# A change to a kernel

A Trainium2 kernel in raw Bass. Each change is traced through the code before it is run; then its result is given, and at the end why.

## The inputs

From the reference program:

~~~python
kernel_name = 'mk_seq_preln_d1_jaxref_r4_a7e169'
~~~

The reference program's inputs, by name, type and shape:

~~~text
L0_attn_x: float32 [4, 512, 512]
L0_attn_w_qkv: float32 [512, 1536]
L0_attn_w_out: float32 [512, 512]
L0_attn_ln_scale: float32 [32]
L0_attn_ln_bias: float32 [32]
L0_ffn_gate_weight: float32 [16, 512]
L0_ffn_expert_bias: float32 [16]
L0_ffn_gate_proj: float32 [16, 256, 512]
L0_ffn_up_proj: float32 [16, 256, 512]
L0_ffn_down_proj: float32 [16, 512, 256]
L0_ffn_shared_gate: float32 [256, 512]
L0_ffn_shared_up: float32 [256, 512]
L0_ffn_shared_down: float32 [512, 256]
~~~

## The kernel

This version passes the check below. Parts that the changes do not touch are left out, as marked.

~~~python
from contextlib import ExitStack
import numpy as np
import concourse.bass as bass
from concourse import mybir
F32 = mybir.dt.float32
F16 = mybir.dt.float16
I32 = mybir.dt.int32
ALU = mybir.AluOpType
ACT = mybir.ActivationFunctionType
AX_X = mybir.AxisListType.X
P = 128
B, N, E = 4, 512, 512
H, D = 16, 32
HG = P // D
NG = H // HG
T = B * N
MB = N // P
EC = E // P
NX, TOPK, NGR, GTOP = 16, 4, 4, 2
GSZ = NX // NGR
FF = 256
FC = FF // P
ROUTE_SCALE = 2.5
EPS = 1e-5
# ... lines 25 to 61 stand in the diff
    t = np.arange(N, dtype=np.float32)[:, None] * inv[None, :]
# ... lines 63 to 72 left out
    c["tie16"] = np.tile((e[None, :] < e[:, None]).reshape(1, NX * NX), (P, 1))
# ... lines 74 to 85 stand in the diff
    with ctx:
# ... lines 87 to 97 stand in the diff
            "p (j h n) -> p j h n", j=2, h=2)
# ... lines 99 to 112 left out
        C = {k: sb("c_" + k, [P, v.shape[1]]) for k, v in cst.items()}
        ident = C["ident"][:]
        ident16 = sb("ident16", [P, P], F16)
        ln_s, ln_b = sb("ln_s", [P, 1]), sb("ln_b", [P, 1])
        eps = sb("eps", [P, 1])
# ... lines 118 to 146 stand in the diff
        sd = sa("sd", [P, MB])
        logit = sa("logit", [P, MB * NX])
# ... lines 149 to 179 stand in the diff
        oct16 = lambda bk: bk[:].bitcast(F16).rearrange("p (c n) -> p c n", c=8)
        consts_in, wqkv_in, wout_in, experts_in = map(sem, ("consts_in", "wqkv_in", "wout_in", "experts_in"))
        stage_in = [sem("stage_in0"), sem("stage_in1")]
        halves_out = [sem("halves_out0"), sem("halves_out1")]
        hi_done, lo_done, xhi_done, xn16_ready, up_used = map(sem, (
            "hi_done", "lo_done", "xhi_done", "xn16_ready", "up_used"))
        xin_in, xres_in, x1_out, xn2_out = map(sem, ("xin_in", "xres_in", "x1_out", "xn2_out"))
# ... lines 187 to 189 left out
        rope_parts, centred, squares, hvar, hstd, qkn_ready = map(sem, (
            "rope_parts", "centred", "squares", "hvar", "hstd", "qkn_ready"))
        v_sb, qkT_ps, qkT_sb = sem("v_sb"), sem("qkT_ps"), sem("qkT_sb")
        qk_lo, norm_known, logits_sb = map(sem, ("qk_lo", "norm_known", "logits_sb"))
        p4_done = [sem("p4_done_even"), sem("p4_done_odd")]
# ... lines 195 to 211 stand in the diff
        fin_out = [sem("fin_out0"), sem("fin_out1")]
# ... lines 213 to 228 stand in the diff
            sp.dma_start(C["ident"][:], cst["ident"]).then_inc(ident_in, 16)
            sp.dma_start(wqkv, w_qkv).then_inc(wqkv_in, 16)
            for k, v in cst.items():
                if k != "ident":
                    sp.dma_start(C[k][:], v).then_inc(consts_in, 16)
# ... lines 234 to 240 left out
            sp.dma_start(xres[:], x[0]).then_inc(xres_in, 16)
# ... lines 242 to 248 stand in the diff
                    sp.wait_ge(lo_done, 2 * (n - 1))
# ... lines 250 to 256 left out
            def load_expert(e):
# ... lines 258 to 272 stand in the diff
            for b in range(B):
                sp.wait_ge(xT_ps, MB * (b + 1))
                sp.dma_start(xin[:], x[min(b + 1, B - 1)]).then_inc(xin_in, 16)
# ... lines 276 to 278 left out
                if b == 2:
                    for j in range(2):
# ... lines 281 to 288 stand in the diff
                    sp.wait_ge(xT_ps, MB * (B + 1))
                    sp.wait_ge(xn2_out, 16)
                    for t in range(2):
# ... lines 292 to 298 stand in the diff
            def load_residual(t):
                sp.dma_start(x1r[:, t.par], x1_dram[bass.ds(t.at(), 1)].rearrange("m p e -> p (m e)")
                             ).then_inc(x1r_in[t.par], 16)
            def store_result(t):
                sp.wait_ge(y_sb, t.at(1))
# ... lines 304 to 324 stand in the diff
            sp.wait_ge(xn2_out, 16 * B)
            for t in range(2):
                load_down(Tile(None, t))
# ... lines 328 to 336 stand in the diff
                sp.wait_ge(halves_out[j], 16 * (NX + 1))
            for t in range(1 + APART, TB + 1):
                shared_step(Tile(None, t))
                if t - 1 - APART < SPLIT:
# ... lines 341 to 353 stand in the diff
            def transposed_rows(b, src, ready, m, done, copied):
# ... lines 355 to 357 left out
                for c in range(EC):
                    mm = pe.transpose(quad(bank[4 + m % 2])[:, c], src[:, m, c * P:c * P + P], ident)
# ... lines 360 to 377 left out
            def logits(b, m):
                pe.wait_ge(x2T_sb, b * MB + (m + 1))
                for c in range(EC):
                    mm = pe.matmul(bank[3][:, m * NX:m * NX + NX], x2T[:, m % 2, c, :], gwT[:, c, :],
# ... lines 382 to 384 left out
            def places(b, bk=bank[4]):
                pe.wait_ge(sel_ready, b + 1)
                for m in range(MB):
                    o = bk[:, m * NX:m * NX + NX]
# ... lines 389 to 401 stand in the diff
                pe.wait_ge(wqkv_in, 16)
# ... lines 403 to 421 left out
                for i in range(NG * MB + 1):
# ... lines 423 to 435 left out
                    if i:
# ... lines 437 to 439 left out
                        for n in range(2):
                            for j in range(HG):
# ... lines 442 to 445 left out
                                mm = pe.matmul(bank[6 + n][r, P * kb:N], w, s_p4[:, (i - 1) % 2, j, 0:N - P * kb],
                                               start=(kb == 0), stop=(kb == MB - 1), skip_group_check=True)
                        mm.then_inc(pv_done, 1)
# ... lines 449 to 456 stand in the diff
                    pe.wait_ge(att_done, b * NG + (g + 1))
                    for m in range(MB):
                        mm = pe.matmul(bank[m][:], attT[:, g, m * P:m * P + P], wout[:, g, :],
# ... lines 460 to 472 left out
            for m in range(MB):
                transposed_rows(B - 1, xn2, xn2_ready, m, x2T_ps, x2T_sb)
                if m:
                    logits(B - 1, m - 1)
# ... lines 477 to 490 stand in the diff
                for c in chunks:
                    for xh, wh in ((0, 0), (0, 1), (1, 0)):
                        w = gu[:, 0, wh, c, :] if e is None else gu[:, bass.ds(e, 1), wh, c, :]
                        mm = pe.matmul(bank[2 + k][:], xgT[:, k, xh * EC + c, :], w,
# ... lines 495 to 515 left out
            def step(t):
                if t.is_(TB):
                    pe.wait_ge(ids_ready, 1)
                    pe.wait_ge(experts_in, 16 * (NX + 1))
                e = None if t.shared() else pe.value_load(expert_id[0:1, bass.ds(t.at(-TB), 1)], min_val=0, max_val=NX)
                pe.wait_ge(gT_sb, t.at(1))
                if not t.below(2):
                    pe.wait_ge(h_ready, t.at(-1))
                gate_up(t, e, range(EC - 1))
                if not t.is_(0):
                    hidden_T(t.plus(-1))
                gate_up(t, e, range(EC - 1, EC)).then_inc(gu_ps, 1)
                if not t.is_(NT - 1):
                    gather_T(t.plus(1))
                if not t.is_(0):
                    down(t.plus(-1))
# ... lines 532 to 550 stand in the diff
            hidden_T(Tile(None, NT - 1))
            down(Tile(None, NT - 1))
        @block.scalar
        def _(act):
# ... lines 555 to 593 left out
                act.activation(xnT[:, :, m * P:m * P + P], quad(bank[4 + m % 2]), ACT.Copy).then_inc(xT_sb, 1)
# ... lines 595 to 602 stand in the diff
                    if before is not None and m == MB - 1:
# ... lines 604 to 641 left out
                act.wait_ge(var2, b + 1)
# ... lines 643 to 648 stand in the diff
            deviation(1)
# ... lines 650 to 672 left out
            def step(t):
                k = t.par
                if not t.is_(0):
                    copy_hidden(t.plus(-1))
                act.wait_ge(gu_ps, t.at(1))
                if not t.below(2):
                    act.wait_ge(up_used, t.at(-1))
                act.activation(sg[:, k], bank[2 + k][:, 0:FF], ACT.Silu, scale=1.0 / (XS * WS)).then_inc(silu_done, 1)
                if not t.is_(NT - 1):
                    copy_T(t.plus(1))
# ... lines 683 to 687 left out
        def _(pool):
# ... lines 689 to 786 stand in the diff
            per_head = lambda a: a.unsqueeze(2).to_broadcast([P, 2 * H, D])
# ... lines 788 to 815 left out
            def ranks(dst, n, tie):
# ... lines 817 to 823 left out
                dve.drain()
# ... lines 825 to 831 stand in the diff
                pr = fl(bi[:]).rearrange("p (g two) -> p g two", two=2)
# ... lines 833 to 865 left out
            def choice_weights(b):
# ... lines 867 to 872 left out
                dve.reciprocal(tmp4[:, 0:MB], tmp4[:, 0:MB])
# ... lines 874 to 881 stand in the diff
                dve.drain()
            def chosen(dst, val):
                c1 = cmp1[:, 0:MB * TOPK * NX].rearrange("p (m k e) -> p m k e", m=MB, k=TOPK)
                dve.tensor_tensor(c1, oh, val, ALU.mult)
                dve.drain()
                dve.tensor_reduce(dst, c1, AX_X, ALU.add)
# ... lines 888 to 920 stand in the diff
                    norm_stats(m, xin, var1 if m == MB - 1 else None)
# ... lines 922 to 943 left out
            def sequence(b, before):
# ... lines 945 to 975 left out
                for i in range(NG * MB):
# ... lines 977 to 987 left out
                    if before is not None:
# ... lines 989 to 998 left out
                        elif i == 6:
# ... lines 1000 to 1015 stand in the diff
                    dve.tensor_tensor(xres[:, m, :], xres[:, m, :], bank[m][:], ALU.add).then_inc(x1_ready, 1)
# ... lines 1017 to 1030 left out
# ... lines 1031 to 1037 stand in the diff
                sequence(r + 1, r)
            group_sums(B - 1)
# ... lines 1040 to 1051 stand in the diff
                big = oh4[:, 0:NX * NX]
                dve.tensor_tensor(big.rearrange("p (e f) -> p e f", e=NX), nt.unsqueeze(1).to_broadcast([P, NX, NX]),
                                  C["tie16"][:].rearrange("p (e f) -> p e f", e=NX), ALU.mult)
# ... lines 1055 to 1086 stand in the diff
# ... lines 1087 to 1091 left out
                elif t == 2:
                    choice_weights(b)
# ... lines 1094 to 1109 stand in the diff
                dve.wait_ge(silu_done, t.at(1))
                dve.tensor_tensor(h, sg[:, k], bank[2 + k][:, FF:2 * FF], ALU.mult).then_inc(up_used, 1)
# ... lines 1112 to 1117 left out
                back = 1.0 / (XS * WS * WS)
# ... lines 1119 to 1126 stand in the diff
                dve.tensor_scalar(h16[:, k, 0], h, hsc[:, k, 2:3], None, ALU.mult)
                dve.drain()
                dve.scalar_tensor_tensor(out=h16[:, k, 1], in0=h, scalar=hsc[:, k, 2:3], in1=h16[:, k, 0],
                                         op0=ALU.mult, op1=ALU.subtract).then_inc(h_ready, 1)
            def output(t):
                k = t.par
                if t.shared():
# ... lines 1134 to 1137 left out
                    dve.scalar_tensor_tensor(out=yy[:, k], in0=bank[5 + k][:], scalar=hsc[:, k, 3:4], in1=x1r[:, k],
                                             op0=ALU.mult, op1=ALU.add).then_inc(y_sb, 1)
                    return
# ... lines 1141 to 1147 stand in the diff
                hidden(t)
                if not t.is_(0):
                    output(t.plus(-1))
# ... lines 1151 to 1158 left out
    up = np.concatenate([a["ffn_shared_up"][None], a["ffn_up_proj"]])
# ... lines 1160 to 1183 left out
~~~

## The check

Each version is built for the chip and then run in the instruction-level simulator with its race detector on. The run must end, and the outputs must be finite and agree with the reference within bounds. A version can fail by a data race, a semaphore race, a deadlock, NaN or inf, wrong values, a read of memory that it has not written, or a refusal by the build. The simulator fills memory that was never written with NaN and refuses most reads of bytes that still belong to an earlier tile.

## Change 1, to the kernel above

~~~diff
--- before.py
+++ after.py
@@ -25,37 +25,38 @@
 TB = T // P
 RT = T * TOPK // P + NX
 NT = TB + RT
-WC = 32
-XW = E + WC
+XW = E + 2
+CAPR = T + P
+XROWS = NX * CAPR + NX * P
 XS, WS = 1024.0, 256.0
 QS = 64.0
 HMAX = 4096.0
 NC6 = EC + FC
 HC = NC6 // 2
 PIECE = HC * E // 2
-JB = T // P
-NCOL = NX * JB
-CH = NCOL // P
+NCOL = 2 * P
 NEG = 1.0e30
 class Tile:
     def __init__(self, r, lo):
-        self.r, self.lo, self.par = r, lo, lo % 2
+        self.r, self.lo, self.par, self.quarter = r, lo, lo % 2, lo % 4
     def at(self, d=0):
-        return self.lo + d if self.r is None else self.r * 2 + (self.lo + d)
+        return self.lo + d if self.r is None else self.r * 4 + (self.lo + d)
     def plus(self, d):
         return Tile(self.r, self.lo + d)
     def uses(self, d=0):
-        return self.lo // 2 + 1 + d if self.r is None else self.r + (self.lo // 2 + 1 + d)
+        return self.lo // 2 + 1 + d if self.r is None else self.r * 2 + (self.lo // 2 + 1 + d)
+    def rounds(self):
+        return self.lo // 4 + 1 if self.r is None else self.r + (self.lo // 4 + 1)
     def is_(self, n):
         return self.r is None and self.lo == n
     def below(self, n):
         return self.r is None and self.lo < n
     def shared(self):
         return self.lo < TB
-def tile_pairs(eng, lo, hi, step):
-    with eng.Fori(0, (hi - lo) // 2) as r:
-        step(Tile(r, lo))
-        step(Tile(r, lo + 1))
+def tile_fours(eng, lo, hi, step):
+    with eng.Fori(0, (hi - lo) // 4) as r:
+        for k in range(4):
+            step(Tile(r, lo + k))
 def constants():
     c = {}
     inv = (1.0 / np.float32(10000.0) ** (np.arange(0, D, 2, dtype=np.float32) / np.float32(D))).astype(np.float32)
@@ -74,12 +75,12 @@
     g = np.arange(NGR)
     c["tie4"] = np.tile((g[None, :] < g[:, None]).reshape(1, NGR * NGR), (P, 1))
     c["iota"] = np.tile(np.arange(NCOL)[None, :], (P, 1))
-    col = np.arange(NCOL).reshape(CH, P).T
-    c["col_piece"] = col % JB
-    c["col_onehot"] = (col // JB)[:, :, None] == e[None, None, :]
-    c["col_id"] = np.repeat((col // JB + 1)[:, :, None], P, 2)
-    c["token"] = np.arange(1, T + 1).reshape(TB, P).T
-    c["free_row"] = (T + 1 + np.arange(P))[:, None]
+    c["token"] = np.arange(T).reshape(TB, P).T
+    c["free_row"] = (T + np.arange(P))[:, None]
+    c["lane"] = np.arange(P)[:, None]
+    c["region"] = np.tile(e[None, :] * CAPR, (P, 1))
+    r = np.arange(RT)
+    c["others"] = np.tile(((r + 1) // 2 * 16)[None, :], (P, 1))
     return {k: np.ascontiguousarray(v.reshape(P, -1).astype(np.float32)) for k, v in c.items()}
 def build(nc, x, w_qkv, w_out, ln_scale, ln_bias, gate_w, expert_bias, w_experts, cst, out):
     ctx = ExitStack()
@@ -87,11 +88,12 @@
         sb = lambda n, s, d=F32: ctx.enter_context(nc.sbuf_tensor(n, s, d))
         sem = lambda n: ctx.enter_context(nc.semaphore(n))
         x1_dram = nc.dram_tensor("x1_scratch", [TB, P, E], F32, kind="Internal").ap()
-        xn_dram = nc.dram_tensor("xn_scratch", [T + P, XW], I32, kind="Internal").ap()
+        xn_dram = nc.dram_tensor("xn_scratch", [T, E], I32, kind="Internal").ap()
+        xs_dram = nc.dram_tensor("xs_scratch", [XROWS, XW], I32, kind="Internal").ap()
         w16_dram = nc.dram_tensor("w16_scratch", [(NX + 1) * P, 2, NC6, E], F16, kind="Internal").ap()
         EW = EC * 2 * FF
         arena = sb("arena", [P, (NX + 1) * EW])
-        EARLY = 5
+        EARLY = 4
         SPLIT = 3
         stage = arena[:, EARLY * EW:EARLY * EW + 2 * HC * E].rearrange("p (j n) -> p j n", j=2)
         halves = arena[:, EARLY * EW + 2 * HC * E:EARLY * EW + 4 * HC * E].bitcast(F16).rearrange(
@@ -118,29 +120,30 @@
         ones = sb("ones", [P, P])
         gwT = sb("gwT", [P, EC, NX])
         ebias = sb("ebias", [P, NX])
-        wrow = sb("wrow", [P, MB, WC])
-        slot_tab = sb("slot_tab", [P, CH, P])
         seen = sb("seen", [P, MB + 1, NX])
-        row_id = sb("row_id", [P, RT], I32)
+        row_off = sb("row_off", [P, RT], I32)
         expert_id = sb("expert_id", [P, RT], I32)
+        others_in = sb("others_in", [P, RT], I32)
+        spare = sb("spare", [P, XW])
+        zero = sb("zero", [P, 1], I32)
+        spare_idx = sb("spare_idx", [P, NX], I32)
         oh4 = sb("oh4", [P, MB * TOPK * NX])
         tmp4 = sb("tmp4", [P, MB])
-        tile_hot = sb("tile_hot", [P, CH, RT])
-        d16, d16i, d2 = sb("d16", [P, 2, NX]), sb("d16i", [P, 2, NX], I32), sb("d2", [P, 3, CH])
-        free = sb("free", [P, RT])
+        d16, d16i = sb("d16", [P, 3, NX]), sb("d16i", [P, 2, NX], I32)
+        ended = sb("ended", [P, 3, RT])
         att = ExitStack()
         sa = lambda n, s, d=F32: att.enter_context(nc.sbuf_tensor(n, s, d))
         xin = sa("xin", [P, MB, E])
         vtok = sa("vtok", [P, MB, E])
         qkn = sa("qkn", [P, 2 * E])
+        sa("gap", [P, 160])
         s_p4 = sa("s_p4", [P, 2, HG, N])
         t1, t2 = s_sq[:, 0:2, :].rearrange("p j n -> p (j n)"), s_sq[:, 2:4, :].rearrange("p j n -> p (j n)")
         xn2 = s_p4[:, 0]
         qk32 = s_p4[:, 1, 2:4, :]
         x2T = s_p4[:, 1, 0:2, :].rearrange("p j (c n) -> p j c n", c=EC)
-        ra = sa("ra", [P, MB * TOPK, P], F16)
-        rb = sa("rb", [P, MB * TOPK, NCOL], F16)
-        cmp = rb[:].rearrange("p i n -> p (i n)").bitcast(F32)
+        xrow = sa("xrow", [P, MB, XW])
+        cmp = sa("cmp", [P, 2 * MB * NX * NX])
         cmp1, cmp2 = cmp[:, 0:MB * NX * NX], cmp[:, MB * NX * NX:2 * MB * NX * NX]
         st = sa("st", [P, MB, 6])
         mv = sa("mv", [P, MB, 2])
@@ -149,31 +152,29 @@
         first = sa("first", [P, 3, MB])
         hs = sa("hs", [P, 3, 2 * H])
         rec = qkn[:, 0:N]
-        xn16 = vtok[:].rearrange("p m e -> p (m e)").bitcast(F16).rearrange("p (m h e) -> p m h e", m=MB, h=2)
+        xn16 = xrow[:, :, 0:E].bitcast(F16).rearrange("p m (h e) -> p m h e", h=2)
         attT = xnT
         sc, bi, mb, rank, ws = (sa(n, [P, MB, NX]) for n in ("sc", "bi", "mb", "rank", "ws"))
         sel = sa("sel", [P, MB, NX])
         gp = sa("gp", [P, 8, MB * NGR * 2])
         ek = sa("ek", [P, MB, TOPK])
-        ki = sa("ki", [P, 3, MB * TOPK], I32)
+        place_id = sa("place_id", [P, MB, TOPK], I32)
         kf = sa("kf", [P, 2, MB * TOPK])
-        tok4 = sa("tok4", [P, MB])
+        w4 = sa("w4", [P, MB, TOPK])
         att.close()
         moe = ExitStack()
         sm = lambda n, s, d=F32: moe.enter_context(nc.sbuf_tensor(n, s, d))
-        xg = sm("xg", [P, 2, XW], I32)
-        hT = sm("hT", [P, 2, 2 * FC, P], F16)
+        xg = sm("xg", [P, 4, XW])
         x1r = sm("x1r", [P, 2, E])
         wd = sm("wd", [P, 2, 2, FC, E], F16)
         xgT = sm("xgT", [P, 2, 2 * EC, P], F16)
+        hT = sm("hT", [P, 2, 2 * FC, P], F16)
         sg = sm("sg", [P, 2, FF])
         hh = sm("hh", [P, 2, FF])
         h16 = sm("h16", [P, 2, 2, FF], F16)
         hsc = sm("hsc", [P, 2, 4])
         yy = sm("yy", [P, 2, E])
-        gidx = sm("gidx", [P, 2], I32)
-        sidx = sm("sidx", [P, 2], I32)
-        wr = sm("wr", [P, 2])
+        sidx = sm("sidx", [P, 4], I32)
         moe.close()
         bank = [ctx.enter_context(nc.psum_tensor(f"bank{i}", [P, 512], F32)) for i in range(8)]
         quad = lambda bk: bk[:].rearrange("p (c n) -> p c n", c=4)
@@ -195,17 +196,15 @@
         scores_ps, sq_done, p4_masked, pv_done, att_done = map(sem, (
             "scores_ps", "sq_done", "p4_masked", "pv_done", "att_done"))
         proj_ps, x1_ready, var2, std2, xn2_ready = map(sem, ("proj_ps", "x1_ready", "var2", "std2", "xn2_ready"))
-        x2T_ps, x2T_sb, logits_ps, scores_sig, sel_ready, pos_ps, ab_ready, tab_ps = map(sem, (
-            "x2T_ps", "x2T_sb", "logits_ps", "scores_sig", "sel_ready", "pos_ps", "ab_ready", "tab_ps"))
-        count_ps, tiles_known, ids_ps, ids_ready = map(sem, (
-            "count_ps", "tiles_known", "ids_ps", "ids_ready"))
-        weights_ready, weights_out, zeros_out, weights_here = map(sem, (
-            "weights_ready", "weights_out", "zeros_out", "weights_here"))
+        x2T_ps, x2T_sb, logits_ps, scores_sig, sel_ready, pos_ps = map(sem, (
+            "x2T_ps", "x2T_sb", "logits_ps", "scores_sig", "sel_ready", "pos_ps"))
+        count_ps, ids_ready, zeros_out = map(sem, ("count_ps", "ids_ready", "zeros_out"))
+        places_ready, tails, scattered, spare_ready, spare_out = map(sem, (
+            "places_ready", "tails", "scattered", "spare_ready", "spare_out"))
         numbers = sem("numbers")
-        xg_in = [sem("xg_in0"), sem("xg_in1")]
-        rows_in = [sem("rows_in0"), sem("rows_in1")]
+        rows_in = [sem("rows_in0"), sem("rows_in1"), sem("rows_in2"), sem("rows_in3")]
         wd_in = [sem("wd_in0"), sem("wd_in1")]
-        added = sem("added")
+        added = [sem("added_even"), sem("added_odd")]
         gT_ps, gT_sb, gu_ps, silu_done, h_ready, hT_ps, hT_sb, y_ps, y_sb = map(sem, (
             "gT_ps", "gT_sb", "gu_ps", "silu_done", "h_ready", "hT_ps", "hT_sb", "y_ps", "y_sb"))
         x1r_in = [sem("x1r_in0"), sem("x1r_in1")]
@@ -213,16 +212,15 @@
         ident_in = sem("ident_in")
         NCST = len(cst) - 1 + 6
         block = ctx.enter_context(nc.Block())
-        FIRST = 11
         def all_tiles(eng, step, routing):
-            for t in range(FIRST):
+            for t in range(TB):
                 step(Tile(None, t))
                 routing(t)
-            tile_pairs(eng, FIRST, TB - 1, step)
-            for t in range(TB - 1, TB + 3):
+            for t in range(TB, TB + 4):
                 step(Tile(None, t))
-            tile_pairs(eng, TB + 3, NT - 1, step)
-            step(Tile(None, NT - 1))
+            tile_fours(eng, TB + 4, NT - 4, step)
+            for t in range(NT - 4, NT):
+                step(Tile(None, t))
         @block.sync
         def _(sp):
             sp.dma_start(xin[:], x[0]).then_inc(xin_in, 16)
@@ -242,7 +240,6 @@
             sp.dma_start(wout, w_out).then_inc(wout_in, 16)
             sp.wait_ge(memset_done, 1)
             zeros = s_p4[:, 0, 0:2, :].rearrange("p j n -> p (j n)")
-            sp.dma_start(xn_dram[T:T + P, :], zeros[:, 0:XW].bitcast(I32)).then_inc(weights_out, 16)
             sp.dma_start(out[T:T + P, :], zeros[:, 0:E]).then_inc(zeros_out, 16)
             def load_half(n):
                 if n >= 2:
@@ -258,15 +255,19 @@
                 sp.dma_start(gu[:, bass.ds(e, 1)].rearrange("p a h c n -> p (a h) (c n)"),
                              w16_dram[bass.ds(e * P, P), :, 0:EC, :].rearrange("p h c n -> p h (c n)")
                              ).then_inc(experts_in, 16)
-            def store_weights(b):
-                sp.wait_ge(weights_ready, b + 1)
-                sp.dma_start(xn_dram[N * b:N * b + N, E:XW].rearrange("(m p) e -> p m e", p=P),
-                             wrow[:].bitcast(I32)).then_inc(weights_out, 16)
             def load_rows(t):
-                k = t.par
-                if not t.below(2):
-                    sp.wait_ge(gT_ps, t.at(-1))
-                sp.dma_start(xg[:, k, 0:E], xn_dram[bass.ds(t.at() * P, P), 0:E]).then_inc(rows_in[k], 16)
+                q = t.quarter
+                if not t.below(4) and t.below(TB + 4):
+                    sp.wait_ge(gT_ps, t.at(-3))
+                if t.shared():
+                    sp.dma_start(xg[:, q, 0:E].bitcast(I32), xn_dram[t.at() * P:t.at() * P + P, :]).then_inc(rows_in[q], 16)
+                    return
+                at = sp.value_load(row_off[0:1, bass.ds(t.at(-TB), 1)], min_val=0, max_val=XROWS - P)
+                if t.below(TB + 4):
+                    sp.wait_ge(h_ready, t.at(-3))
+                else:
+                    sp.wait_ge(numbers, t.at(-1 - TB))
+                sp.dma_start(xg[:, q].bitcast(I32), xs_dram[bass.ds(at, P), :]).then_inc(rows_in[q], 16)
             NH = 2 * (NX + 1)
             load_half(0)
             load_half(1)
@@ -281,8 +282,11 @@
                         sp.wait_ge(halves_out[j], 16 * EARLY)
                     for e in range(EARLY):
                         load_expert(e)
-                if b:
-                    store_weights(b - 1)
+                if b == 0:
+                    sp.wait_ge(spare_ready, 1)
+                    for j in range(NX):
+                        at = NX * CAPR + j * P
+                        sp.dma_start(xs_dram[at:at + P, :], spare[:].bitcast(I32)).then_inc(spare_out, 16)
                 sp.wait_ge(x1_ready, MB * (b + 1))
                 sp.dma_start(x1_dram[MB * b:MB * b + MB].rearrange("m p e -> p m e"), xres[:]).then_inc(x1_out, 16)
                 if b == B - 1:
@@ -292,7 +296,7 @@
                         load_rows(Tile(None, t))
                 sp.wait_ge(xn16_ready, b + 1)
                 sp.dma_start(xn_dram[N * b:N * b + N, 0:E].rearrange("(m p) e -> p m e", p=P),
-                             xn16.rearrange("p m h e -> p m (h e)").bitcast(I32)).then_inc(xn2_out, 16)
+                             xrow[:, :, 0:E].bitcast(I32)).then_inc(xn2_out, 16)
                 if b + 1 < B:
                     sp.wait_ge(x1_out, 16 * (b + 1))
                     sp.dma_start(xres[:], x[b + 1]).then_inc(xres_in, 16)
@@ -304,21 +308,18 @@
                 sp.dma_start(out[bass.ds(t.at() * P, P), :], yy[:, t.par]).then_inc(fin_out[t.par], 16)
             def load_down(t):
                 k = t.par
+                e = 0 if t.shared() else sp.value_load(expert_id[0:1, bass.ds(t.at(-TB), 1)], min_val=0, max_val=NX)
                 if not t.below(2):
                     sp.wait_ge(y_ps, t.at(-1))
-                e = 0 if t.shared() else sp.value_load(expert_id[0:1, bass.ds(t.at(-TB), 1)], min_val=0, max_val=NX)
                 sp.dma_start(wd[:, k].rearrange("p h c n -> p h (c n)"),
                              w16_dram[bass.ds(e * P, P), :, EC:NC6, :].rearrange("p h c n -> p h (c n)")
                              ).then_inc(wd_in[k], 16)
             def shared_step(t):
-                if t.r is not None or t.lo < TB - 2:
+                if t.below(TB - 2):
                     load_rows(t.plus(2))
                 if not t.below(3):
                     store_result(t.plus(-3))
                     load_residual(t.plus(-1))
-            def shared_and_expert(t):
-                shared_step(t)
-                load_expert(t.at(EARLY + SPLIT - 1))
             sp.wait_ge(proj_ps, MB * B)
             sp.wait_ge(xT_sb, MB * (B + 1))
             sp.wait_ge(x1_out, 16 * B)
@@ -328,9 +329,9 @@
                 load_residual(Tile(None, t))
             shared_step(Tile(None, 0))
             APART = NX - EARLY - SPLIT
-            for t in (1, 2):
-                shared_and_expert(Tile(None, t))
-            tile_pairs(sp, 3, 1 + APART, shared_and_expert)
+            for t in range(1, 1 + APART):
+                shared_step(Tile(None, t))
+                load_expert(t + EARLY + SPLIT - 1)
             for n in range(NH - 2, NH):
                 store_half(n)
             for j in range(2):
@@ -341,13 +342,23 @@
                     load_expert(EARLY + t - 1 - APART)
                 elif t - 1 - APART == SPLIT:
                     load_expert(NX)
-                    store_weights(B - 1)
+            def routed_step(t):
+                if not t.is_(NT - 2) and not t.is_(NT - 1):
+                    load_rows(t.plus(2))
+                load_down(t)
             sp.wait_ge(ids_ready, 1)
-            load_down(Tile(None, TB))
+            sp.wait_ge(spare_out, 16 * NX)
+            sp.wait_ge(scattered, 16 * (B * MB * TOPK + NX))
+            load_rows(Tile(None, TB))
+            load_rows(Tile(None, TB + 1))
             store_result(Tile(None, TB - 2))
-            load_down(Tile(None, TB + 1))
+            routed_step(Tile(None, TB))
             store_result(Tile(None, TB - 1))
-            tile_pairs(sp, TB + 2, NT, load_down)
+            for t in range(TB + 1, TB + 4):
+                routed_step(Tile(None, t))
+            tile_fours(sp, TB + 4, NT - 4, routed_step)
+            for t in range(NT - 4, NT):
+                routed_step(Tile(None, t))
         @block.tensor
         def _(pe):
             pe.wait_ge(ident_in, 16)
@@ -389,13 +400,6 @@
                     pe.matmul(o, C["before"][:], sel[:, m, :], start=True, stop=False)
                     mm = pe.matmul(o, ones[:], seen[:, m, :], start=False, stop=True)
                 mm.then_inc(pos_ps, 1)
-            def table(b, bk=bank[5]):
-                pe.wait_ge(ab_ready, b + 1)
-                for h in range(CH):
-                    for i in range(MB * TOPK):
-                        mm = pe.matmul(bk[:, h * P:h * P + P], rb[:, i, h * P:h * P + P], ra[:, i, :],
-                                       start=(i == 0), stop=(i == MB * TOPK - 1))
-                mm.then_inc(tab_ps, 1)
             def sequence(b, before):
                 if before is not None:
                     pe.wait_ge(x1_ready, b * MB)
@@ -449,8 +453,6 @@
                     if before is not None:
                         if i == 7:
                             places(before)
-                        if i == 15:
-                            table(before)
                 pe.wait_ge(wout_in, 16)
                 pe.wait_ge(sq_done, b * (NG * MB * HG) + NG * MB * HG)
                 for g in range(NG):
@@ -477,14 +479,11 @@
             logits(B - 1, MB - 1)
             def gather_T(t):
                 k = t.par
-                if t.shared():
-                    pe.wait_ge(rows_in[k], t.uses() * 16)
-                else:
-                    pe.wait_ge(xg_in[k], t.plus(-TB).uses() * 16)
+                pe.wait_ge(rows_in[t.quarter], t.rounds() * 16)
                 if not t.below(2):
                     pe.wait_ge(gT_sb, t.at(-1))
                 for c in range(2 * EC):
-                    mm = pe.transpose(oct16(bank[k])[:, c], xg[:, k, 0:E].bitcast(F16)[:, c * P:c * P + P], ident16[:])
+                    mm = pe.transpose(oct16(bank[k])[:, c], xg[:, t.quarter, 0:E].bitcast(F16)[:, c * P:c * P + P], ident16[:])
                 mm.then_inc(gT_ps, 1)
             def gate_up(t, e, chunks):
                 k = t.par
@@ -532,19 +531,9 @@
             def routing(t):
                 if t == 3:
                     places(B - 1, bank[7])
-                elif t == 7:
-                    table(B - 1, bank[7])
-                elif t == 9:
+                elif t == 4:
                     pe.wait_ge(sel_ready, B + 1)
                     pe.matmul(bank[7][:, 0:NX], ones[:], seen[:, 0, :], start=True, stop=True).then_inc(count_ps, 1)
-                elif t == 10:
-                    pe.wait_ge(tiles_known, 1)
-                    for h in range(CH):
-                        pe.matmul(bank[7][:, 0:RT], slot_tab[:, h, :], tile_hot[:, h, :], start=(h == 0), stop=(h == CH - 1))
-                    for h in range(CH):
-                        mm = pe.matmul(bank[7][:, RT:2 * RT], C["col_id"][:, h * P:h * P + P], tile_hot[:, h, :],
-                                       start=(h == 0), stop=(h == CH - 1))
-                    mm.then_inc(ids_ps, 1)
             pe.wait_ge(experts_in, 16 * EARLY)
             gather_T(Tile(None, 0))
             all_tiles(pe, step, routing)
@@ -595,8 +584,6 @@
             def sequence(b, before):
                 for m in range(MB):
                     act.wait_ge(qkv_ps, b * (3 * MB) + (3 * m + 3))
-                    if m == 0 and before is not None:
-                        act.wait_ge(xn2_out, b * 16)
                     act.activation(vtok[:, m, :], bank[2][:], ACT.Copy).then_inc(v_sb, 1)
                     if m:
                         qkT(b, m - 1)
@@ -643,6 +630,9 @@
                 act.activation(sd[:], mv[:, :, 1], ACT.Sqrt, bias=eps[:, 0:1]).then_inc(std2, 1)
                 copy_first(b + 1, 2)
                 copy_first(b + 1, 3)
+                if before is not None:
+                    act.wait_ge(xn2_out, b * 16)
+                    act.wait_ge(scattered, b * (16 * MB * TOPK))
                 for m in range(MB):
                     act.wait_ge(xn2_ready, b * MB + (m + 1))
                     act.activation(xn16[:, m, 0, :], xn2[:, m, :], ACT.Copy, scale=XS).then_inc(xhi_done, 1)
@@ -689,98 +679,82 @@
             pool.memset(eps[:], EPS)
             pool.memset(ones[:], 1.0)
             pool.memset(seen[:, 0, :], 0.0)
-            pool.memset(slot_tab[:], 0.0)
-            pool.memset(wrow[:], 0.0)
             pool.memset(s_p4[:, 0, 0:2, :], 0.0)
+            pool.memset(zero[:], 0)
             pool.drain()
-            pool.memset(tile_hot[:], 0.0).then_inc(memset_done, 1)
+            pool.memset(spare[:], 0.0).then_inc(memset_done, 1)
             pool.wait_ge(consts_in, 16 * NCST)
-            def sequence(b):
+            ROUND = 16 * MB
+            def row_weights(b, k):
+                if k == 0:
+                    pool.wait_ge(places_ready, b + 1)
+                else:
+                    pool.wait_ge(scattered, b * (ROUND * TOPK) + k * ROUND)
+                pool.tensor_tensor(xrow[:, :, E + 1], w4[:, :, k], ones[:, 0:MB], ALU.mult).then_inc(tails, 1)
+            def place_rows(k):
+                for m in range(MB):
+                    pool.indirect_dma_start(out=xs_dram, out_offset=bass.IndirectOffsetOnAxis(
+                        ap=place_id[:, m, k:k + 1], axis=0), in_=xrow[:, m].bitcast(I32), in_offset=None).then_inc(scattered, 16)
+            def sequence(b, before):
                 for i in range(NG * MB):
+                    k = i - 9
+                    if before is not None and 0 <= k < TOPK:
+                        row_weights(before, k)
                     for j in range(HG):
                         pool.wait_ge(p4_done[j % 2], b * (NG * MB * 2) + (2 * i + j // 2 + 1))
+                        if before is not None and 0 <= k < TOPK and j == HG - 1:
+                            pool.wait_ge(tails, before * TOPK + (k + 1))
                         d = s_p4[:, i % 2, j, 0:P]
                         pool.tensor_tensor(d, d, C["causal"][:], ALU.mult).then_inc(p4_masked, 1)
-            sequence(0)
+                    if before is not None and 0 <= k < TOPK:
+                        place_rows(k)
+            sequence(0, None)
             with pool.Fori(0, B - 1) as r:
-                sequence(r + 1)
-            def weight(t):
-                k = t.par
-                pool.wait_ge(gT_ps, t.at(1))
-                pool.wait_ge(h_ready, t.at(-1))
-                e = pool.value_load(expert_id[0:1, bass.ds(t.at(-TB), 1)], min_val=0, max_val=NX)
-                pool.tensor_copy(wr[:, k:k + 1], xg[:, k, E:XW].bitcast(F32)[:, bass.ds(e, 1)]
-                                 ).then_inc(weights_here, 1)
-            def gather_numbers(t, again=False):
+                sequence(r + 1, r)
+            for k in range(TOPK):
+                row_weights(B - 1, k)
+                pool.wait_ge(tails, (B - 1) * TOPK + (k + 1))
+                place_rows(k)
+            pool.wait_ge(ids_ready, 1)
+            for e in range(NX):
+                pool.indirect_dma_start(out=xs_dram, out_offset=bass.IndirectOffsetOnAxis(ap=spare_idx[:, e:e + 1], axis=0),
+                                        in_=spare[:].bitcast(I32), in_offset=None).then_inc(scattered, 16)
+            def row_numbers(t):
+                q = t.quarter
+                pool.tensor_tensor(sidx[:, q:q + 1], xg[:, q, E:E + 1].bitcast(I32), zero[:], ALU.add).then_inc(numbers, 1)
+            def scatter(t):
+                k, q = t.par, t.quarter
+                pool.indirect_dma_start(out=out, out_offset=bass.IndirectOffsetOnAxis(ap=sidx[:, q:q + 1], axis=0),
+                                        in_=yy[:, k], in_offset=None, compute_op=ALU.add).then_inc(added[k], 16)
+            def step(t):
+                k, n = t.par, t.plus(-TB)
+                if t.below(TB + 3):
+                    others = (n.lo + 1) // 2 * 16
+                else:
+                    others = pool.value_load(others_in[0:1, bass.ds(t.at(-TB), 1)], min_val=16, max_val=8 * RT)
+                pool.wait_ge(numbers, n.at(1))
                 if not t.below(TB + 2):
-                    pool.wait_ge(xg_in[t.par], t.plus(-TB).uses(0 if again else -1) * 16)
-                pool.tensor_copy(gidx[:, t.par:t.par + 1], row_id[:, bass.ds(t.at(-TB), 1)]).then_inc(numbers, 1)
-            def scatter_numbers(t):
-                pool.tensor_copy(sidx[:, t.par:t.par + 1], row_id[:, bass.ds(t.at(-TB), 1)]).then_inc(numbers, 1)
-            def gather(t):
-                k = t.par
-                pool.indirect_dma_start(out=xg[:, k], out_offset=None, in_=xn_dram,
-                                        in_offset=bass.IndirectOffsetOnAxis(ap=gidx[:, k:k + 1], axis=0)
-                                        ).then_inc(xg_in[k], 16)
-            def scatter(t):
-                k = t.par
-                pool.indirect_dma_start(out=out, out_offset=bass.IndirectOffsetOnAxis(ap=sidx[:, k:k + 1], axis=0),
-                                        in_=yy[:, k], in_offset=None, compute_op=ALU.add).then_inc(added, 16)
-            def weight_and_rows(t):
-                weight(t.plus(-2))
-                pool.wait_ge(weights_here, t.at(-1 - TB))
-                pool.wait_ge(numbers, t.at(-1 - TB) * 2 if not t.below(TB + 4) else t.at(2 - TB))
-                if t.is_(NT - 1):
-                    gather_numbers(t.plus(-1), again=True)
-                else:
-                    gather_numbers(t.plus(1))
-                gather(t)
-            def step(t):
-                weight_and_rows(t)
-                pool.wait_ge(y_sb, t.at(-3))
-                pool.wait_ge(added, t.at(-4 - TB) * 16)
-                scatter_numbers(t.plus(-3))
-                scatter(t.plus(-4))
-            pool.wait_ge(ids_ready, 1)
-            gather_numbers(Tile(None, TB))
-            pool.wait_ge(xn2_out, 16 * B)
-            pool.wait_ge(weights_out, 16 * (B + 1))
-            pool.wait_ge(gT_ps, TB - 1)
-            pool.wait_ge(numbers, 1)
-            gather_numbers(Tile(None, TB + 1))
-            gather(Tile(None, TB))
-            pool.wait_ge(gT_ps, TB)
-            pool.wait_ge(numbers, 2)
-            scatter_numbers(Tile(None, TB))
-            gather(Tile(None, TB + 1))
-            gather_numbers(Tile(None, TB + 2))
-            for t in range(TB + 2, TB + 4):
-                weight_and_rows(Tile(None, t))
+                    pool.wait_ge(added[k], n.uses(-1) * 16)
+                if not t.is_(TB):
+                    pool.wait_ge(added[1 - k], others)
+                if not t.is_(NT - 2) and not t.is_(NT - 1):
+                    pool.wait_ge(rows_in[t.plus(2).quarter], t.plus(2).rounds() * 16)
+                pool.wait_ge(y_sb, t.at(1))
+                row_numbers(t.plus(2))
+                scatter(t)
             for k in range(2):
                 pool.wait_ge(fin_out[k], 16 * TB // 2)
             pool.wait_ge(zeros_out, 16)
-            t = Tile(None, TB + 4)
-            weight_and_rows(t)
-            pool.wait_ge(y_sb, t.at(-3))
-            scatter_numbers(t.plus(-3))
-            scatter(t.plus(-4))
-            step(Tile(None, TB + 5))
-            tile_pairs(pool, TB + 6, NT - 2, step)
-            step(Tile(None, NT - 2))
-            step(Tile(None, NT - 1))
-            for t in range(NT, NT + 4):
-                t = Tile(None, t)
-                if t.below(NT + 2):
-                    weight(t.plus(-2))
-                pool.wait_ge(y_sb, t.at(-3))
-                pool.wait_ge(added, t.at(-4 - TB) * 16)
-                pool.wait_ge(numbers, RT + t.at(-2 - TB))
-                if t.below(NT + 3):
-                    scatter_numbers(t.plus(-3))
-                else:
-                    gather_numbers(t.plus(-4), again=True)
-                scatter(t.plus(-4))
-            pool.wait_ge(added, 16 * RT)
+            for t in range(TB, TB + 2):
+                pool.wait_ge(rows_in[t % 4], Tile(None, t).rounds() * 16)
+                row_numbers(Tile(None, t))
+            for t in range(TB, TB + 4):
+                step(Tile(None, t))
+            tile_fours(pool, TB + 4, NT - 4, step)
+            for t in range(NT - 4, NT):
+                step(Tile(None, t))
+            for k in range(2):
+                pool.wait_ge(added[k], 16 * RT // 2)
         @block.vector
         def _(dve):
             heads = lambda a: a.rearrange("p (h d) -> p h d", d=D)
@@ -825,7 +799,7 @@
                 dve.tensor_reduce(dst, c1, AX_X, ALU.add)
                 dve.drain()
             def group_sums(b):
-                dve.tensor_copy(tok4[:], C["token"][:, bass.ds(b * MB, MB)])
+                dve.tensor_copy(xrow[:].bitcast(I32)[:, :, E], C["token"][:, bass.ds(b * MB, MB)])
                 dve.wait_ge(scores_sig, b + 1)
                 dve.tensor_tensor(bi[:], sc[:], ebias[:].unsqueeze(1).to_broadcast([P, MB, NX]), ALU.add)
                 dve.drain()
@@ -874,8 +848,6 @@
                 dve.drain()
                 dve.tensor_tensor(ws[:], ws[:], tmp4[:, 0:MB].unsqueeze(2).to_broadcast([P, MB, NX]), ALU.mult)
                 dve.drain()
-                dve.wait_ge(weights_out, b * 16 + 16)
-                dve.tensor_scalar(wrow[:, :, 1:NX + 1], ws[:], ROUTE_SCALE, None, ALU.mult).then_inc(weights_ready, 1)
                 oh = oh4[:].rearrange("p (m k e) -> p m k e", m=MB, k=TOPK)
                 dve.tensor_tensor(oh, rank[:].unsqueeze(2).to_broadcast([P, MB, TOPK, NX]),
                                   C["iota"][:, 0:TOPK].unsqueeze(1).unsqueeze(3).to_broadcast([P, MB, TOPK, NX]), ALU.is_equal)
@@ -888,33 +860,17 @@
                 dve.drain()
             def choice_values():
                 chosen(ek[:], C["iota"][:, 0:NX].unsqueeze(1).unsqueeze(1).to_broadcast([P, MB, TOPK, NX]))
+                chosen(w4[:], row(ws[:]))
+                dve.tensor_scalar(w4[:], w4[:], ROUTE_SCALE, None, ALU.mult)
             def choice_places(b, bk=bank[4]):
                 dve.wait_ge(pos_ps, b + 1)
                 pk = kf[:, 0, :].rearrange("p (m k) -> p m k", m=MB)
                 chosen(pk, row(bk[:, 0:MB * NX].rearrange("p (m e) -> p m e", m=MB)))
                 dve.tensor_copy(seen[:, 0, :], seen[:, MB, :])
-                dve.tensor_copy(ki[:, 0, :], kf[:, 0, :])
-                dve.drain()
-                dve.tensor_scalar(ki[:, 1, :], ki[:, 0, :], P - 1, None, ALU.bitwise_and)
-                dve.tensor_scalar(ki[:, 2, :], ki[:, 0, :], P.bit_length() - 1, None, ALU.logical_shift_right)
-                dve.drain()
-                dve.tensor_copy(kf[:, 0, :], ki[:, 1, :])
-                dve.tensor_copy(kf[:, 1, :], ki[:, 2, :])
-                dve.drain()
-                dve.scalar_tensor_tensor(out=kf[:, 1, :], in0=ek[:].rearrange("p m k -> p (m k)"), scalar=float(JB),
-                                         in1=kf[:, 1, :], op0=ALU.mult, op1=ALU.add)
-                dve.drain()
-            def place_rows(m):
-                for i in range(m * TOPK, m * TOPK + TOPK):
-                    dve.tensor_scalar(ra[:, i, :], C["iota"][:, 0:P], kf[:, 0, i:i + 1], None, ALU.is_equal)
-                    k = dve.tensor_scalar(rb[:, i, :], C["iota"][:], kf[:, 1, i:i + 1], tok4[:, i // TOPK:i // TOPK + 1],
-                                          ALU.is_equal, ALU.mult)
-                if m == MB - 1:
-                    k.then_inc(ab_ready, 1)
-            def add_table(b, bk=bank[5]):
-                dve.wait_ge(tab_ps, b + 1)
-                dve.tensor_tensor(slot_tab[:].rearrange("p h r -> p (h r)"), slot_tab[:].rearrange("p h r -> p (h r)"),
-                                  bk[:, 0:NCOL], ALU.add)
+                dve.scalar_tensor_tensor(out=kf[:, 1, :], in0=ek[:].rearrange("p m k -> p (m k)"), scalar=float(CAPR),
+                                         in1=kf[:, 0, :], op0=ALU.mult, op1=ALU.add)
+                dve.drain()
+                dve.tensor_copy(place_id[:].rearrange("p m k -> p (m k)"), kf[:, 1, :]).then_inc(places_ready, 1)
             def first_norm_stats(n):
                 dve.wait_ge(xin_in, n * 16)
                 for m in range(MB):
@@ -1000,16 +956,12 @@
                             choice_values()
                         elif i == 8:
                             choice_places(before)
-                        elif 9 <= i < 9 + MB:
-                            place_rows(i - 9)
                     if i == 12:
                         first_norm_stats(b + 2)
                     if i == 14:
                         first_norm(b + 2)
                 finish(b, NG - 1)
                 split_lo(b, NG * MB - 1)
-                if before is not None:
-                    add_table(before)
                 dve.wait_ge(xres_in, b * 16 + 16)
                 for m in range(MB):
                     dve.wait_ge(proj_ps, b * MB + (m + 1))
@@ -1031,7 +983,7 @@
             dve.tensor_copy(ident16[:], C["ident16"][:])
             dve.tensor_scalar(ln_s[:], ln_s[:], QS, None, ALU.mult)
             dve.tensor_scalar(ln_b[:], ln_b[:], QS, None, ALU.mult)
-            dve.wait_ge(weights_out, 16)
+            dve.tensor_copy(spare[:, E:E + 1].bitcast(I32), C["free_row"][:]).then_inc(spare_ready, 1)
             dve.wait_ge(zeros_out, 16)
             sequence(0, None)
             with dve.Fori(0, B - 1) as r:
@@ -1040,12 +992,15 @@
             group_choice()
             def find_tiles():
                 dve.wait_ge(count_ps, 1)
-                nt, base = d16[:, 0, :], d16[:, 1, :]
+                nt, base, end = d16[:, 0, :], d16[:, 1, :], d16[:, 2, :]
                 dve.tensor_scalar(nt, bank[7][:, 0:NX], float(P - 1), None, ALU.add)
+                dve.tensor_tensor(base, bank[7][:, 0:NX], C["region"][:], ALU.add)
                 dve.drain()
                 dve.tensor_copy(d16i[:, 0, :], nt)
+                dve.tensor_scalar(end, base, C["lane"][:, 0:1], None, ALU.add)
                 dve.drain()
                 dve.tensor_scalar(d16i[:, 1, :], d16i[:, 0, :], P.bit_length() - 1, None, ALU.logical_shift_right)
+                dve.tensor_copy(spare_idx[:], end)
                 dve.drain()
                 dve.tensor_copy(nt, d16i[:, 1, :])
                 dve.drain()
@@ -1055,32 +1010,33 @@
                 dve.drain()
                 dve.tensor_reduce(base, big.rearrange("p (e f) -> p e f", e=NX), AX_X, ALU.add)
                 dve.drain()
-                hot = C["col_onehot"][:].rearrange("p (h e) -> p h e", h=CH)
-                for i, v in enumerate((base, nt)):
-                    o = oh4[:, i * CH * NX:(i + 1) * CH * NX].rearrange("p (h e) -> p h e", h=CH)
-                    dve.tensor_tensor(o, hot, v.unsqueeze(1).to_broadcast([P, CH, NX]), ALU.mult)
-                    dve.drain()
-                    dve.tensor_reduce(d2[:, i, :], o, AX_X, ALU.add)
-                dve.drain()
-                dve.tensor_tensor(d2[:, 2, :], C["col_piece"][:], d2[:, 1, :], ALU.is_lt)
-                dve.tensor_tensor(d2[:, 0, :], d2[:, 0, :], C["col_piece"][:], ALU.add)
-                dve.drain()
-                dve.scalar_tensor_tensor(out=d2[:, 0, :], in0=d2[:, 0, :], scalar=1.0, in1=d2[:, 2, :], op0=ALU.add, op1=ALU.mult)
-                dve.drain()
-                dve.tensor_scalar(d2[:, 0, :], d2[:, 0, :], -1.0, None, ALU.add)
-                dve.drain()
-                for h in range(CH):
-                    k = dve.tensor_scalar(tile_hot[:, h, :], C["iota"][:, 0:RT], d2[:, 0, h:h + 1], None, ALU.is_equal)
-                k.then_inc(tiles_known, 1)
-            def find_rows():
-                dve.wait_ge(ids_ps, 1)
-                dve.tensor_scalar(free[:], bank[7][:, 0:RT], 0.0, C["free_row"][:, 0:1], ALU.is_equal, ALU.mult)
-                dve.drain()
-                dve.scalar_tensor_tensor(out=free[:], in0=bank[7][:, 0:RT], scalar=-1.0, in1=free[:],
-                                         op0=ALU.add, op1=ALU.add)
-                dve.tensor_copy(expert_id[:], bank[7][:, RT:2 * RT])
-                dve.drain()
-                dve.tensor_copy(row_id[:], free[:]).then_inc(ids_ready, 1)
+                dve.tensor_tensor(end, base, nt, ALU.add)
+                dve.drain()
+                per_tile = cmp[:, 0:RT * NX].rearrange("p (t e) -> p t e", t=RT)
+                past, rows, same = ended[:, 0, :], ended[:, 1, :], ended[:, 2, :]
+                dve.tensor_tensor(per_tile, end.unsqueeze(1).to_broadcast([P, RT, NX]),
+                                  C["iota"][:, 0:RT].unsqueeze(2).to_broadcast([P, RT, NX]), ALU.is_le)
+                dve.drain()
+                dve.tensor_reduce(past, per_tile, AX_X, ALU.add)
+                dve.drain()
+                dve.tensor_tensor(per_tile, per_tile, nt.unsqueeze(1).to_broadcast([P, RT, NX]), ALU.mult)
+                dve.drain()
+                dve.tensor_reduce(rows, per_tile, AX_X, ALU.add)
+                dve.tensor_tensor(same[:, 1:RT], past[:, 1:RT], past[:, 0:RT - 1], ALU.is_equal)
+                dve.drain()
+                dve.scalar_tensor_tensor(out=same[:, 1:RT], in0=same[:, 1:RT], scalar=-16.0, in1=C["others"][:, 1:RT],
+                                         op0=ALU.mult, op1=ALU.add)
+                dve.tensor_tensor(rows, C["iota"][:, 0:RT], rows, ALU.subtract)
+                dve.drain()
+                dve.tensor_scalar(rows, rows, float(P), None, ALU.mult)
+                dve.tensor_copy(others_in[:, 1:RT], same[:, 1:RT])
+                dve.drain()
+                dve.scalar_tensor_tensor(out=rows, in0=past, scalar=float(CAPR), in1=rows, op0=ALU.mult, op1=ALU.add)
+                dve.drain()
+                dve.tensor_scalar(past, past, 1.0, float(NX), ALU.add, ALU.min)
+                dve.tensor_copy(row_off[:], rows)
+                dve.drain()
+                dve.tensor_copy(expert_id[:], past).then_inc(ids_ready, 1)
             def routing(t):
                 b = B - 1
                 if t < 4:
@@ -1094,16 +1050,10 @@
                     choice_values()
                 elif t == 3:
                     choice_places(b, bank[7])
-                elif 4 <= t < 4 + MB:
-                    place_rows(t - 4)
-                elif t == 8:
-                    add_table(b, bank[7])
                     dve.drain()
                     dve.engine_nop().then_inc(sel_ready, 1)
-                elif t == 9:
+                elif t == 4:
                     find_tiles()
-                elif t == 10:
-                    find_rows()
             def hidden(t):
                 k = t.par
                 h, mx = hh[:, k], hsc[:, k, 0:1]
@@ -1119,8 +1069,7 @@
                 if t.shared():
                     dve.tensor_scalar(hsc[:, k, 3:4], hsc[:, k, 1:2], back, None, ALU.mult)
                 else:
-                    dve.wait_ge(weights_here, t.at(1 - TB))
-                    dve.tensor_scalar(hsc[:, k, 3:4], hsc[:, k, 1:2], back, wr[:, k:k + 1], ALU.mult, ALU.mult)
+                    dve.tensor_scalar(hsc[:, k, 3:4], hsc[:, k, 1:2], back, xg[:, t.quarter, E + 1:E + 2], ALU.mult, ALU.mult)
                 dve.drain()
                 if not t.below(2):
                     dve.wait_ge(hT_ps, t.at(-1))
@@ -1141,7 +1090,7 @@
                 if t.below(TB + 2):
                     dve.wait_ge(fin_out[k], 16 * TB // 2)
                 else:
-                    dve.wait_ge(added, t.at(-TB - 1) * 16)
+                    dve.wait_ge(added[k], t.plus(-TB).uses(-1) * 16)
                 dve.wait_ge(y_ps, t.at(1))
                 dve.tensor_scalar(yy[:, k], bank[5 + k][:], hsc[:, k, 3:4], None, ALU.mult).then_inc(y_sb, 1)
             def step(t):
~~~

### Trace

1. The diff in order, facts only.
 - Constants: `XW` 544→514, new `CAPR`=2176 and `XROWS`=36864, `NCOL` stays 256. `Tile` works in fours, with `quarter` and `rounds`.
 - `constants()`: `col_*` go; `lane`, `region`, `others` come; `token` and `free_row` become zero-based.
 - Memory: new `xs_dram`, `EARLY` 5→4, new `spare`, `spare_idx`, `row_off`, `others_in`, `ended`, `xrow`, `place_id`, `w4`, `gap`. `xg` gets four slots, `hT` moves, `ra`/`rb`/tables go.
 - Semaphores: `rows_in` ×4, `added` ×2, `places_ready`, `tails`, `scattered`, `spare_ready`, `spare_out`.
 - SP: row loads by `row_off`, spare slabs, expert schedule. PE: table products removed. ACT: waits move. Pool: scatters replace gathers. DVE: places, `find_tiles`, weight from `xg`.

2. Loop cover. TB=16, RT=80, NT=96. Tiles 0..15, 16..19, then (92-20)/4=18 trips of four, then 92..95: all 96. For r=0, lo=20, `plus(-1)` gives 19, quarter 3, `rounds`=5; tile 19 is the fifth user of slot 3. The last trip (r=17, lo=23) gives tile 91, and `plus(2)` gives 93. Closed.

3. Experts. Early 0..3; `APART`=9; t=1..9 loads 7..15; t=10..12 loads 4..6; t=13 loads 16. Stage and halves take three expert slots, 4..6, which are loaded after the `halves_out` waits. The other residents of the arena are in omitted lines.

4. Overlay in bytes. Old region: `xin` 0–8192, `vtok` –16384, `qkn` –20480, `gap` –21120, `s_p4` –37504, then `xrow`. New region: `xg` –8224, `x1r` –12320, `wd` –20512, `xgT` –24608, `hT` –26656, `sg` –28704, `hh` –30752, `h16` –32800, `hsc` –32832, `yy` –36928, `sidx` –36944. Everything ends below `xrow`, so `xrow`, `cmp` and `w4` survive into the tile phase. Early loads of tiles 0 and 1 touch only 0–4104, inside `xin`. `gap` keeps `wd` off `xn2`. `xgT` covers parts of `xn2` rows m=0 and 1, and ACT's final order there lies in omitted lines.

5. Space. Outside the overlay growth is about 0.2 KiB; inside, `xrow` 8224 + `gap` 640 less `ra` 4096 gives about 4.6 KiB. The total cannot be formed, since several allocations are omitted.

6. `xrow` reuse. ACT waits `scattered >= b*256` and `xn2_out >= 16b` before `xn16`. Sequence b-1's 16 scatters give exactly 256. DVE's low half follows `xhi_done`, so the token write and `place_id` in the following round come after those DMAs. Between rounds Pool waits `b*256 + k*64`, the full issued total, so partial increments of four in-flight DMAs cannot satisfy it early. Closed.

7. Does `w4` get overwritten while Pool reads it? Pool waits `tails` before mask j=3 of i=9..12, and that mask raises `p4_masked`, which the attention chain needs. DVE's next `choice_values` is a sequence later. Closed. Pool's wait on `places_ready` at i=9 depends on DVE i=8 and PE i=7, both served by masks already issued, so there is no cycle.

8. Places. `ek*2176 + pos` is exact in fp32. Spare rows are count..count+127, at most 2175 within a region, since count ≤ 2048. Used tiles are at least 64, so unused tiles number at most 16, matching sixteen slabs; the largest `row_off` is 34816+15*128=36736=`XROWS-P`. SP waits 16*(64+16)=1280 on `scattered` and 256 on `spare_out`. Every row read has been written.

9. `find_tiles`. 80*16=1280 elements fit in `cmp` (2048). Drains separate `past`, `rows`, `same`, and `others_in` precedes the `ids_ready` increment. An expert of zero count has end=base and is skipped. `others_in[:,0]` is never loaded. Bank 7 is rewritten by the count product only after `sel_ready` B+1, which follows DVE's read. Closed.

10. `xg` slots. Loading n≥4 waits `numbers >= n-1`; that increment is Pool's step n-4, after `y_sb` of tile n-4, hence after `hidden` read the weight and PE read the row. Tiles 16..19 wait `gT_ps` and `h_ready` at t-3. At steps 94 and 95 `row_numbers` reads old slots 0 and 1 without a new load; they hold finished tiles 92 and 93, whose scatters were waited for. `sidx` is closed by the same `added[k]` wait.

11. Progress near tile 16. SP loads 16 and 17 before storing 14. PE step 15 needs tile 16's rows before `down(14)`; of `y_sb` SP has by then required only 14, from DVE step 14. `load_down(16)` needs `y_ps` 15, from PE step 15. No cycle.

12. Scatter order. For n from 3 on of the same expert as n-1, `others` drops 16, so scatter n-1 may be in flight. Tokens of one expert are distinct and only its last tile has free rows. Are two unused tiles also "same"? Yes: `past` is 16 for both, and both add into rows T..T+127. Neither `added[k]` (n-2) nor `added[1-k]` (n-3) nor `y_sb` orders them. The Trainium skill's DMA page warns that overlapping accumulates lose writes. Here every addend is zero (`spare` weight 0, inputs 0), so no value can change. It is an unordered pair on trash rows; it fails only if the race detector resolves indirect rows inside DRAM.

13. `spare` start. Pool's memset raises `memset_done`; DVE writes `spare[:, E:E+1]` before its `zeros_out` wait, and the removed `weights_out` wait formerly implied the memset. Whether DVE waits `memset_done` just above is in omitted lines. SP's reads follow `spare_ready`.

14. New operands. Pool touches SBUF only; its int32 add of equal dtypes is the exact form in the Trainium skill's GPSIMD page. DVE's PSUM reads take one PSUM input each. `xrow[:, :, 0:E]` bitcasts keep a contiguous last dimension.

15. Weighing. Values, counts and slot reuse close. The riskiest access is the adjacent unused tiles' add into the trash rows (step 12), whose values are kept by `pool.memset(spare[:], 0.0)`; second is the `spare` write of step 13. Neither is a certain failure on the printed lines, so the forecast is a pass, with a data race as the main alternative.

Verdict before the run: it passes the check (chance of passing: 62 in 100).

### Result

The version failed with a data race.

~~~text
RaceCondition: Single-core race (core 0)
READ(out) without proper synchronization with prior op WRITE(out) that updates added_odd to 592, but this READ only waited on added_odd >= 576. Both are SDMA packets (numbered per (queue, engine) ring, over the whole run, in the order their producers registered them): prior is packet #153 on SWDGE queue 0 (qPoolDynamic) engine 0; current is packet #154 on SWDGE queue 0 (qPoolDynamic) engine 0: same ring (engine 0), but no packet from #153 up to (not including) #154 carries DMB, and a bit on the later packet itself orders nothing before it. Remedy: DMB on the earlier packet (or one between them [cut]
Prior Instruction I-6233 :  PL DMACopy out=[dt.float32@out_set:[[512, 2176], [1, 512]]] in=[dt.float32@yy_set+512:[[1024, 128], [1, 512]], dt.int32@sidx_set+1:[[4, 128], [1, 1]], R[Pool_last_index_6231]] queue=qPoolDynamic mode=Copy oob_is_err=True cce_op=AluOpType.add single_packet=False ant_dge_precooked=False  update:S[added_odd]+=16
Current Instruction I-6267 :  PL DMACopy out=[dt.float32@out_set:[[512, 2176], [1, 512]]] in=[dt.float32@yy_set:[[1024, 128], [1, 512]], dt.int32@sidx_set+2:[[4, 128], [1, 1]], R[Pool_last_index_6265]] queue=qPoolDynamic mode=Copy oob_is_err=True cce_op=AluOpType.add single_packet=False ant_dge_precooked=False  update:S[added_even]+=16
~~~

## Trying a fix

Step 12 found it: the prior (`added_odd` to 592, packet #153, `sidx_set+1`) is n=73, the current (#154, `sidx_set+2`) is n=74, both unused. `same` lowers the wait from 592 to 576. It must be zero at `past`=16. The remedy text is cut.

~~~diff
--- before.py
+++ after.py
@@ -1023,5 +1023,6 @@
                 dve.drain()
                 dve.tensor_reduce(rows, per_tile, AX_X, ALU.add)
-                dve.tensor_tensor(same[:, 1:RT], past[:, 1:RT], past[:, 0:RT - 1], ALU.is_equal)
+                dve.scalar_tensor_tensor(out=same[:, 1:RT], in0=past[:, 1:RT], scalar=NX - 0.5, in1=past[:, 0:RT - 1],
+                                         op0=ALU.min, op1=ALU.is_equal)
                 dve.drain()
                 dve.scalar_tensor_tensor(out=same[:, 1:RT], in0=same[:, 1:RT], scalar=-16.0, in1=C["others"][:, 1:RT],
~~~

For an unused tile `past` is 16, the minimum gives 15.5, and no integer equals it, so `others` stays whole and n=74 waits for 592. Tiles of one expert keep the overlap. The largest wait, at n=79, is 640, within `8 * RT`, and counts only scatters already issued. No memory or semaphore is added. The risks are the new pair of operations in one instruction and a fault later in the run. Chance of passing: 86 in 100.

The patched version passed the check.

The pass confirms that keeping `same` at zero where `past` is 16 removes the race. The patched version was not run on a chip. The patch cures the fault: each such scatter now waits for all earlier ones. It gives up the overlap between neighbouring unused tiles only; tiles of one expert keep the lowered wait. No other printed place makes the same exception.

## Why change 1 failed

The deciding rule is on the DMA page of the Trainium skill: sharing a ring does not order two accumulates into the same bytes, so the later one has to wait for the earlier one's completion semaphore, or a write that lands in between is lost.

Before the change, `pool.wait_ge(added, t.at(-4 - TB) * 16)` made every scatter wait for all earlier ones. On a chip the lost addend here would be zero, by the code, so no value would change (not run).

The trace in hindsight. Step 12 found the pair but went wrong in its last sentence: "it fails only if the race detector resolves indirect rows inside DRAM". A detector that resolves rows sees two unused tiles on identical rows. One that does not would see all of `out` touched by both and object as well, to same-expert neighbours too. The patched version keeps the lowered wait between those neighbours and passed, so the condition was met, and it offered no escape.

That the addends are zero, as the step says, answers only the failure by wrong values; the check lists a data race apart from it. The printed `scalar=-16.0`, `ALU.is_equal` on `past` and the single `free_row` table were enough to forecast this.

Step 15 is right that `pool.memset(spare[:], 0.0)` keeps the values, but a memset orders no DMA, and its forecast of a pass left the unordered pair standing. Step 13's doubt about the start of `spare` applies equally to the patched version, which keeps those lines and was not refused.

To carry over. When a wait between accumulating scatters is relaxed because neighbouring tiles have distinct rows, test the equality that grants it on padding tiles as well. Where every overlapping addend is zero, adding zeros keeps the values but does not order the accesses.
